# A change to a kernel

A Trainium2 kernel in Tile for eight cores. Each change is traced through the code before it is run; then its result is given, and at the end why.

## The inputs

From the reference program:

~~~python
kernel_name = 'mk_flamingo_gated_d1_seqx_r4_2591c2'
~~~

The reference program's inputs, by name, type and shape, before any split over the cores:

~~~text
x: bfloat16 [16, 256, 256]
ctx_1024: bfloat16 [16, 256, 256]
g_xattn: bfloat16 [1]
g_ffn: bfloat16 [1]
L0_xattn_Wq: bfloat16 [256, 256]
L0_xattn_bq: bfloat16 [256]
L0_xattn_Wk: bfloat16 [256, 256]
L0_xattn_bk: bfloat16 [256]
L0_xattn_Wv: bfloat16 [256, 256]
L0_xattn_bv: bfloat16 [256]
L0_xattn_Wo: bfloat16 [256, 256]
L0_xattn_bo: bfloat16 [256]
L0_ffn_Wr: bfloat16 [256, 8]
L0_ffn_br: bfloat16 [8]
L0_ffn_W1: bfloat16 [8, 256, 1024]
L0_ffn_b1: bfloat16 [8, 1024]
L0_ffn_W2: bfloat16 [8, 1024, 256]
L0_ffn_b2: bfloat16 [8, 256]
~~~

## The kernel

This version passes the check below.

~~~python
from concourse import mybir, bass
from concourse.masks import make_identity
from concourse.libnrt import PhysicalAddress, logical_to_physical_core_id
from concourse.kernels.custom_comms.operand import get_peer_info
BF = mybir.dt.bfloat16
F32 = mybir.dt.float32
I32 = mybir.dt.int32
U32 = mybir.dt.uint32
ACT = mybir.ActivationFunctionType
OP = mybir.AluOpType
AX = mybir.AxisListType
NU = 6
NT = 12
NCH = 4
def input_shard_spec():
    s = (("core_a", "core_b", "hbm"), None, None)
    return {"x": s, "ctx_1024": s}
def peer(arm, r):
    l = arm.logical - arm.logical % 8 + r
    return PhysicalAddress.from_phys(logical_to_physical_core_id(l, arm.pa.node_id), arm.pa.node_id)
def kernel(tc, ins, outs):
    nc = tc.nc
    V, S, G, T = nc.vector, nc.scalar, nc.gpsimd, nc.tensor
    with (
        tc.sbuf_pool(name="cst", bufs=1) as cp,
        tc.sbuf_pool(name="E", bufs=1) as ep,
        tc.sbuf_pool(name="wrk", bufs=2) as wp,
        tc.sbuf_pool(name="hbuf", bufs=3) as hp,
        tc.psum_pool(name="pH", bufs=2) as pH,
        tc.psum_pool(name="pM", bufs=2) as pM,
    ):
        pools = {}
        pS_cm = tc.psum_pool(name="pS", bufs=2)
        pools["S"] = pS_cm.__enter__()
        def big(name):
            return pools["S"].tile([128, 2, 512], F32, name=name, tag="S")
        def pg(name):
            return pools["G"].tile([128, 512], F32, name=name, tag="G")
        def ph(name, dt=F32):
            return pH.tile([128, 512 if dt == F32 else 1024], dt, name=name, tag="H")
        def pm(name, dt=F32):
            return pM.tile([128, 512 if dt == F32 else 1024], dt, name=name, tag="M")
        def ct(shape, dt, name):
            return cp.tile(shape, dt, name=name)
        ENG = mybir.EngineType
        sched = tc.manual_schedule(engines={ENG.PE, ENG.Activation, ENG.DVE, ENG.Pool, ENG.SP})
        sched.__enter__()
        warm = ct([128, 1], F32, "warm")
        V.memset(warm[:], 0.0)
        S.activation(warm[:], warm[:], ACT.Sqrt)
        zer = ct([128, 512], BF, "zer")
        V.memset(zer[:], 0.0)
        eps = ct([128, 1], F32, "eps")
        nh = ct([128, 2, 1], F32, "nh")
        V.memset(nh[:], -0.5)
        V.memset(eps[:], 1e-5)
        xin, cin = ins["x"], ins["ctx_1024"]
        x_sb = [ct([128, 2, 256], BF, "x_sb%d" % b) for b in range(2)]
        c_sb = [ct([128, 2, 256], BF, "c_sb%d" % b) for b in range(2)]
        W = {n: ct([128, 2, 256], BF, n) for n in ("Wq", "Wk", "Wv", "Wo")}
        def ldw(eng, n):
            eng.dma_start(out=W[n][:], in_=ins["L0_xattn_" + n][:, :].rearrange("(c p) n -> p c n", p=128))
        def ldx(eng, t, src, b):
            eng.dma_start(out=t[b][:], in_=src[b].rearrange("(h p) d -> p h d", p=128))
        brow = ct([4, 128], BF, "brow")
        gg = ct([128, 2], BF, "gg")
        bo = ct([1, 256], BF, "bo")
        Wr = ct([128, 2, 8], BF, "Wr")
        br = ct([128, 8], BF, "br")
        b1n = ct([8, 1024], BF, "b1n")
        b2n = ct([128, 256], BF, "b2n")
        G.memset(b2n[:], 0.0)
        ldx(nc.sync, x_sb, xin, 0)
        ldx(nc.scalar, c_sb, cin, 0)
        ldw(nc.scalar, "Wk")
        ldw(nc.sync, "Wq")
        ldw(nc.sync, "Wv")
        ldx(nc.sync, c_sb, cin, 1)
        ldx(nc.sync, x_sb, xin, 1)
        ldw(nc.sync, "Wo")
        W1 = ct([128, 8, 2, 1024], BF, "W1")
        W2 = ct([128, 8, 8, 256], BF, "W2")
        for e in range(8):
            nc.sync.dma_start(out=W1[:, e], in_=ins["L0_ffn_W1"][e].rearrange("(c p) h -> p c h", p=128))
            nc.sync.dma_start(out=W2[:, e], in_=ins["L0_ffn_W2"][e].rearrange("(c p) d -> p c d", p=128))
        ident = ct([128, 128], BF, "ident")
        ut = ct([128, 128], BF, "ut")
        pidx = ct([128, 1], I32, "pidx")
        io128i = ct([128, 128], I32, "io128i")
        G.memset(ident[:], 0.0)
        G.affine_select(out=ident[:], in_=ident[:], compare_op=OP.not_equal, fill=1.0, base=0, pattern=[[-1, 128]], channel_multiplier=1)
        G.iota(pidx[:], pattern=[[0, 1]], base=0, channel_multiplier=1)
        G.iota(io128i[:], pattern=[[1, 128]], base=0, channel_multiplier=0)
        G.memset(ut[:], 0.0)
        G.affine_select(out=ut[:], in_=ut[:], compare_op=OP.is_ge, fill=1.0, base=0, pattern=[[-1, 128]], channel_multiplier=1)
        nc.gpsimd.dma_start(out=brow[0:2, :], in_=ins["L0_xattn_bq"][:].rearrange("(a b) -> a b", a=2))
        nc.gpsimd.dma_start(out=brow[2:4, :], in_=ins["L0_xattn_bv"][:].rearrange("(a b) -> a b", a=2))
        nc.gpsimd.dma_start(out=gg[:, 0:1], in_=ins["g_xattn"][:].unsqueeze(0).broadcast_to([128, 1]))
        nc.gpsimd.dma_start(out=gg[:, 1:2], in_=ins["g_ffn"][:].unsqueeze(0).broadcast_to([128, 1]))
        nc.gpsimd.dma_start(out=bo[:], in_=ins["L0_xattn_bo"][:].unsqueeze(0))
        nc.gpsimd.dma_start(out=Wr[:], in_=ins["L0_ffn_Wr"][:, :].rearrange("(c p) n -> p c n", p=128))
        nc.gpsimd.dma_start(out=br[:], in_=ins["L0_ffn_br"][:].unsqueeze(0).broadcast_to([128, 8]))
        nc.gpsimd.dma_start(out=b1n[:], in_=ins["L0_ffn_b1"][:, :])
        nc.gpsimd.dma_start(out=b2n[0:8, :], in_=ins["L0_ffn_b2"][:, :])
        iom = ct([128, 128, 8], BF, "iom")
        io64 = ct([128, 64, NU], BF, "io64")
        G.tensor_scalar(iom[:], io128i[:].unsqueeze(2).broadcast_to([128, 128, 8]), -256.0, None, OP.add)
        G.tensor_copy(io64[:], io128i[:, 0:64].unsqueeze(2).broadcast_to([128, 64, NU]))
        pm16 = ct([128, 2], F32, "pm16")
        half = ct([128, 1], I32, "half")
        bqk = ct([128, 2], F32, "bqk")
        bvT = ct([128, 2], BF, "bvT")
        tbo = ct([128, 2, 256], BF, "tbo")
        row0 = ct([128, 128], BF, "row0")
        tboT = ct([128, 2], F32, "tboT")
        csn = ct([128, 8], F32, "csn")
        def consts1():
            V.tensor_single_scalar(half[:], pidx[:], 16, op=OP.bitwise_and)
            V.tensor_scalar(pm16[:, 1:2], half[:], 1.0 / 16, None, OP.mult)
            V.tensor_scalar(pm16[:, 0:1], pm16[:, 1:2], -1.0, 1.0, OP.mult, OP.add)
        def biases1():
            tpb = ph("tpb", BF)
            T.transpose(tpb[:, 0:4], brow[:], ident[0:4, 0:4])
            V.tensor_copy(bqk[:], tpb[:, 0:2])
            V.tensor_copy(bvT[:], tpb[:, 2:4])
        def biases2():
            p = ph("tbop")
            for k in range(2):
                T.matmul(p[0:1, 0:256], bvT[:, k:k + 1], W["Wo"][:, k], start=k == 0, stop=False)
            T.matmul(p[0:1, 0:256], ones[0:1, 0:1], bo[:], start=False, stop=True)
            for k in range(2):
                T.matmul(p[:, 256:264], ones[:], Wr[:, k], start=k == 0, stop=k == 1)
            for dk in range(2):
                ds_ = slice(dk * 128, dk * 128 + 128)
                for k in range(2):
                    T.matmul(p[:, 272 + dk:273 + dk], W["Wo"][:, k, ds_], bvT[:, k:k + 1], start=k == 0, stop=False)
                T.matmul(p[:, 272 + dk:273 + dk], bo[0:1, ds_], ones[0:1, 0:1], start=False, stop=True)
            V.tensor_scalar(tbo[0:1], p[0:1, 0:256].unsqueeze(1).broadcast_to([1, 2, 256]), tg[0:1, 0:1], None, OP.mult)
            V.tensor_scalar(csn[:], p[:, 256:264], -1.0, None, OP.mult)
            V.tensor_scalar(tboT[:], p[:, 272:274], tg[:, 0:1], None, OP.mult)
        def ln_stats(src, name):
            st = wp.tile([128, 2, 6], F32, name=name + "st", tag="st")
            mv = wp.tile([128, 2, 2], F32, name=name + "mv", tag="mv")
            for i in range(2):
                V.bn_stats(st[:, i], src(i))
            for i in range(2):
                V.bn_aggr(mv[:, i], st[:, i])
            return mv
        def ln_rstd(mv, name):
            t = wp.tile([128, 2, 1], F32, name=name + "t", tag="nt")
            z = wp.tile([128, 2, 1], F32, name=name + "z", tag="nz")
            a = wp.tile([128, 2, 1], F32, name=name + "a", tag="na")
            y = wp.tile([128, 2, 1], F32, name=name + "y", tag="ny")
            V.tensor_scalar(t[:], mv[:, :, 1:2], 1e-5, None, OP.add)
            if name == "l2":
                G.tensor_tensor(y[:], t[:], nh[:], OP.pow)
                yield y
                return
            V.tensor_scalar(y[:].bitcast(I32), t[:].bitcast(I32), -0.5, 1597463007.0, OP.mult, OP.add)
            V.tensor_scalar(z[:], t[:], -0.5, None, OP.mult)
            yield y
            for _ in range(2):
                V.tensor_tensor(a[:], y[:], y[:], OP.mult)
                yield y
                V.tensor_tensor(a[:], a[:], z[:], OP.mult)
                yield y
                V.scalar_tensor_tensor(y[:], a[:], 1.5, y[:], OP.add, OP.mult)
                yield y
        cT = [ct([128, 2, 256], BF, "cT%d" % b) for b in range(2)]
        xnb = ct([128, 2, 256], BF, "xnb")
        xnT = [ct([128, 2, 256], BF, "xnT%d" % b) for b in range(2)]
        qT = [ct([128, 2, 256], BF, "qT%d" % b) for b in range(2)]
        kT = [ct([128, 2, 2, 256], BF, "kT%d" % b) for b in range(2)]
        vp = [ct([128, 2, 16, 17], BF, "vp%d" % b) for b in range(2)]
        def tr_in(src):
            tp = ph("tp", BF)
            for k in range(2):
                for i in range(2):
                    T.transpose(tp[:, k * 256 + i * 128:k * 256 + i * 128 + 128], src[:, i, k * 128:k * 128 + 128], ident[:])
            return tp
        def evac(eng, dst, src):
            if eng is S:
                S.copy(dst, src)
            else:
                eng.tensor_copy(dst, src)
        def mmk(b, w, src, p):
            for m in range(2):
                for k in range(2):
                    T.matmul(p[m], W[w][:, k, m * 128:m * 128 + 128], src[b][:, k], start=k == 0, stop=k == 1)
        def evk(b, m, p, act):
            for par in range(2):
                if act:
                    S.activation(kT[b][:, par, m], p[m], ACT.Copy, scale=pm16[:, par:par + 1])
                else:
                    V.tensor_scalar(kT[b][:, par, m], p[m], pm16[:, par:par + 1], None, OP.mult)
        def evk2(b, pt, act):
            for par in range(2):
                o = kT[b][:, par].rearrange("p m t -> p (m t)")
                if act:
                    S.activation(o, pt, ACT.Copy, scale=pm16[:, par:par + 1])
                else:
                    V.tensor_scalar(o, pt, pm16[:, par:par + 1], None, OP.mult)
        def evq(b, m, p):
            V.tensor_scalar(qT[b][:, m], p[m], bqk[:, m:m + 1], None, OP.add)
        def mmv(b):
            p = ph("vps")
            for i in range(2):
                for k in range(2):
                    T.matmul(p[:, i * 256:i * 256 + 256], cT[b][:, k, i * 128:i * 128 + 128], W["Wv"][:, k], start=k == 0, stop=k == 1)
            return p
        def evv(b, p):
            V.tensor_scalar(vp[b][:, :, :, 0:16], p[:].rearrange("p (i h d) -> p i h d", i=2, d=16), tg[:, 0:1], None, OP.mult)
        def xnorm(b, mv1, rs1):
            xn = xnb
            for i in range(2):
                V.tensor_scalar(xn[:, i], x_sb[b][:, i], mv1[:, i, 0:1], rs1[:, i], OP.subtract, OP.mult)
            return xn
        E = [ep.tile([128, 2, 16, 256], BF, name="E%d" % b, tag="E%d" % b) for b in range(2)]
        spare = []
        def dm(n=2):
            for _ in range(n):
                T.matmul(spare[-1], zer[:, 0:128], zer[:, 0:240], start=True, stop=True)
        def score_tile(b, g, kc, nd=2):
            m, rp = g // 2, g % 2
            sp = big("sp")
            if nd < 0:
                for i in range(-nd):
                    T.matmul(sp[:, i], zer[:, 0:128], zer[:], start=True, stop=True)
            else:
                dm(nd)
            for par in range(2):
                for j in range(2):
                    r = 32 * (2 * rp + j)
                    T.matmul(sp[:, j, par * 256:par * 256 + 256], kT[b][r:r + 32, par, m, kc * 128:kc * 128 + 128],
                             qT[b][r:r + 32, m, :], start=True, stop=True, tile_position=(r, 0))
            S.activation(E[b][:, kc, g * 4:g * 4 + 4, :].rearrange("p h q -> p (h q)"),
                         sp[:].rearrange("p a b -> p (a b)"), ACT.Exp, scale=0.25)
        def av(b, o3, h, hd):
            for kc in range(2):
                T.matmul(o3[h][:, hd], E[b][:, kc, hd, h * 128:h * 128 + 128], vp[b][:, kc, hd], start=kc == 0, stop=kc == 1)
        def av_tile():
            t = pm("avp")
            spare.append(t[:, 272:512])
            return t[:, 0:272].rearrange("p (h d) -> p h d", d=17)
        tg = ct([128, 2], F32, "tg")
        x2 = [ct([128, 2, 256], F32, "x2%d" % b) for b in range(2)]
        mine = [ct([128, 256], BF, "mine%d" % c) for c in range(4)]
        x2Tb = ct([128, 2, 256], F32, "x2Tb")
        rdall = ct([128, 64], F32, "rdall")
        flag = ct([1, 1], I32, "flag")
        fs = ct([1, 16], F32, "fs")
        fr = ct([1, 8, 16], F32, "fr")
        def attn_tail(b, o3, d, pt):
            aos = []
            tp = pt("aot", BF)
            xp = ph("x2p")
            T.matmul(xp[:], row0[:], tbo[:].rearrange("p a d -> p (a d)"), start=True, stop=False)
            T.matmul(xp[:], ident[:], x_sb[b][:].rearrange("p h d -> p (h d)"), start=False, stop=False)
            aT = wp.tile([128, 2, 2, 128], BF, name="aT", tag="aT")
            rd = rdall[:, 32 * b:32 * b + 32].rearrange("p (h n o) -> p h n o", h=2, o=1)
            for h in range(2):
                V.reciprocal(rd[:, h], o3[h][:, :, 16:17])
            for h in range(2):
                ao = wp.tile([128, 16, 16], BF, name="ao", tag="ao")
                V.tensor_tensor(ao[:], o3[h][:, :, 0:16], rd[:, h].broadcast_to([128, 16, 16]), OP.mult)
                aos.append(ao[:].rearrange("p h d -> p (h d)"))
            yield 1
            for h in range(2):
                for k in range(2):
                    T.transpose(tp[:, k * 256 + h * 128:k * 256 + h * 128 + 128], aos[h][:, k * 128:k * 128 + 128], ident[:])
            V.tensor_copy(aT[:].rearrange("p k h t -> p (k h t)"), tp[:, 0:512])
            yield 1
            def wo():
                for h in range(2):
                    for k in range(2):
                        T.matmul(xp[:, h * 256:h * 256 + 256], aT[:, k, h], W["Wo"][:, k], start=False, stop=h + k == 2)
            if b == 1:
                wo()
                xts = [pt("x2Tp")[:, 0:256], ph("x2Tq")[:, 0:256]]
            else:
                xt = pt("x2Tp")
                xts = [xt[:, 0:256], xt[:, 256:512]]
            for dk in range(2):
                o = xts[dk]
                ds_ = slice(dk * 128, dk * 128 + 128)
                for k in range(2):
                    T.matmul(o, W["Wo"][:, k, ds_], aT[:, k].rearrange("p h t -> p (h t)"), start=k == 0, stop=False)
                for h in range(2):
                    T.matmul(o[:, h * 128:h * 128 + 128], x_sb[b][:, h, ds_], ident[:], start=False, stop=h == 1)
            st = wp.tile([128, 2, 6], F32, name="l2st", tag="st")
            mv = wp.tile([128, 2, 2], F32, name="l2mv", tag="mv")
            x2T = x2Tb
            if b == 0:
                xs = x2Tb[:].rearrange("p k t -> p (k t)").bitcast(BF).rearrange("p (s k t) -> p s k t", s=2, k=2)
                for dk in range(2):
                    V.tensor_scalar(xs[:, 0, dk], xts[dk], tboT[:, dk:dk + 1], None, OP.add)
                for dk in range(2):
                    V.scalar_tensor_tensor(xs[:, 1, dk], xts[dk], tboT[:, dk:dk + 1], xs[:, 0, dk], OP.add, OP.subtract)
                x2T = xs
            else:
                for i in range(2):
                    V.bn_stats(st[:, i], xp[:, i * 256:i * 256 + 256])
                for dk in range(2):
                    S.activation(x2T[:, dk], xts[dk], ACT.Identity, bias=tboT[:, dk:dk + 1])
                S.copy(x2[b][:].rearrange("p h d -> p (h d)"), xp[:])
            yield 1
            if b == 0:
                wo()
                for i in range(2):
                    V.bn_stats(st[:, i], xp[:, i * 256:i * 256 + 256])
                S.copy(x2[b][:].rearrange("p h d -> p (h d)"), xp[:])
            for i in range(2):
                V.bn_aggr(mv[:, i], st[:, i])
            yield 1
            for rs in ln_rstd(mv, "l2"):
                pass
            d["mv"], d["x2T"], d["rs"] = mv, x2T, rs
            yield 1
        UO = ct([128, 512], BF, "UO")
        ones = ct([128, 128], BF, "ones")
        U8 = ct([8, 3, 8], BF, "U8")
        io8 = ct([128, 8], U32, "io8")
        iof = ct([8, NT], F32, "iof")
        thr = ct([8, NU], F32, "thr")
        cB = ct([8, NT], F32, "cB")
        ecol = ct([8, 1], BF, "ecol")
        nbm = ct([128, 8, 8], F32, "nbm")
        def consts3():
            V.scalar_tensor_tensor(UO[:, 0:128], ident[:], -512.0, ut[:], OP.mult, OP.add)
            V.tensor_copy(io8[:], io128i[:, 0:8])
        def consts4():
            tp = ph("b1tp", BF)
            for c in range(8):
                T.transpose(tp[:, c * 8:c * 8 + 8], b1n[:, c * 128:c * 128 + 128], ident[0:8, 0:8])
            S.copy(nbm[:].rearrange("p c e -> p (c e)"), tp[:, 0:64])
        def consts5():
            G.tensor_copy(U8[:, 0], ut[0:8, 0:8])
            G.tensor_tensor(U8[:, 1], ut[0:8, 0:8], ident[0:8, 0:8], OP.add)
            G.tensor_scalar(U8[:, 2], ut[0:8, 0:8], 64.0, None, OP.mult)
            G.tensor_copy(iof[:], io128i[0:8, 0:NT])
            G.tensor_scalar(thr[:], iof[:, 0:NU], 64.0, 128.0, OP.mult, OP.add)
            G.tensor_scalar(cB[:], iof[:], -64.0, 640.0, OP.mult, OP.add)
            G.tensor_copy(ecol[:], pidx[0:8, :])
        Wrf = ct([128, 2, 8], F32, "Wrf")
        G.tensor_copy(Wrf[:], Wr[:])
        xh = [ct([128, 256], BF, "xh%d" % c) for c in range(4)]
        M = ct([128, 4, 2, 8], BF, "M")
        mx = ct([128, 4, 8], F32, "mx")
        P = [ct([128, 128, 8], BF, "P%d" % c) for c in range(4)]
        PU = ct([128, 4, 64, NU], BF, "PU")
        gt = [ct([128, 2, 8], BF, "gt%d" % b) for b in range(2)]
        gT = ct([128, 512], BF, "gT")
        G.memset(gT[:], 0.0)
        oh = ct([8, NT], BF, "oh")
        ui = ct([1, NT], I32, "ui")
        nbu = ct([128, 8, NT], F32, "nbu")
        wu = ct([128, 4, NT], BF, "wu")
        gu = ct([128, 4, NT], BF, "gu")
        xgq = [[ct([128, 512], BF, "xg%d%d" % (q, k)) for k in range(2)] for q in range(2)]
        xgu = [ct([128, 384], BF, "xgu%d" % k) for k in range(2)]
        GT = [ct([128, 8, 128], BF, "GT%d" % c) for c in range(4)]
        GU = [ct([128, 512], BF, "GU%d" % j) for j in range(3)]
        y = [ct([128, 256], BF, "y%d" % i) for i in range(11)]
        rkb = ct([8, 512], BF, "rkb")
        wmb = [ct([128, 2, 8], BF, "wm%d" % b) for b in range(2)]
        nub = ct([8, 1], BF, "nub")
        def logits(b, d):
            c0 = 2 * b
            mv, x2T, rs = d["mv"], d["x2T"], d["rs"]
            L = wp.tile([128, 2, 8], F32, name="L", tag="L")
            ix = wp.tile([128, 2, 8], U32, name="ix", tag="ix")
            lg = ph("lg")
            for h in range(2):
                if b == 0:
                    for i in range(4):
                        T.matmul(lg[:, h * 8:h * 8 + 8], x2T[:, i // 2, i % 2, h * 128:h * 128 + 128], Wr[:, i % 2], start=i == 0, stop=i == 3)
                else:
                    for k in range(2):
                        T.matmul(lg[:, h * 8:h * 8 + 8], x2T[:, k, h * 128:h * 128 + 128], Wrf[:, k], start=k == 0, stop=k == 1)
            yield 1
            for h in range(2):
                V.scalar_tensor_tensor(L[:, h], csn[:], mv[:, h, 0:1], lg[:, h * 8:h * 8 + 8], OP.mult, OP.add)
            for h in range(2):
                V.scalar_tensor_tensor(L[:, h], L[:, h], rs[:, h], br[:], OP.mult, OP.add)
            for h in range(2):
                V.max(mx[:, c0 + h], L[:, h])
            for h in range(2):
                V.max_index(ix[:, h], mx[:, c0 + h], L[:, h])
            V.tensor_tensor(M[:, c0:c0 + 2], io8[:].unsqueeze(1).unsqueeze(1).broadcast_to([128, 2, 2, 8]),
                            ix[:, :, 0:2].unsqueeze(3).broadcast_to([128, 2, 2, 8]), OP.is_equal)
            nmr = wp.tile([128, 2, 1], F32, name="nmr", tag="nmr")
            V.scalar_tensor_tensor(nmr[:], mv[:, :, 0:1], -1.0, rs[:], OP.mult, OP.mult)
            for h in range(2):
                if b == 1:
                    S.activation(xh[c0 + h][:], x2[b][:, h], ACT.Identity, scale=rs[:, h], bias=nmr[:, h])
                else:
                    G.tensor_scalar(xh[c0 + h][:], x2[b][:, h], mv[:, h, 0:1], rs[:, h], OP.subtract, OP.mult)
            yield 1
        def ranks(b):
            c0 = 2 * b
            wmt = ph("wmt")
            for h in range(2):
                o = wmt[:, h * 8:h * 8 + 8]
                for k in range(2):
                    T.matmul(o, UO[:, 0:128], M[:, c0 + h, k], start=k == 0, stop=c0 + h == 0 and k == 1)
                for c in range(c0 + h):
                    for k in range(2):
                        T.matmul(o, ones[:], M[:, c, k], start=False, stop=c == c0 + h - 1 and k == 1)
            yield 1
            wm = wmb[b]
            V.tensor_scalar(wm[:], wmt[:, 0:16].rearrange("p (h e) -> p h e", h=2), 256.0, None, OP.add)
            yield 1
            for q in range(2):
                es = slice(4 * q, 4 * q + 4)
                for h in range(2):
                    V.tensor_tensor(P[c0 + h][:, :, es], iom[:, :, es], wm[:, h, es].unsqueeze(1).broadcast_to([128, 128, 4]), OP.is_equal)
                    yield 1
        def gather_mm(gps, cs, qs=(0, 1), ks=(0, 1)):
            for q in qs:
                for k in ks:
                    for c in cs:
                        T.matmul(gps[q][k][:], xh[c][:, k * 128:k * 128 + 128], P[c][:, :, 4 * q:4 * q + 4].rearrange("p s e -> p e s"),
                                 start=c == 0, stop=c == 3)
        def gather_ev(gps, q):
            V.tensor_copy(xgq[q][0][:], gps[q][0][:])
            S.copy(xgq[q][1][:], gps[q][1][:])
        def tables():
            st = ph("stp")
            for c in range(4):
                for k in range(2):
                    T.matmul(st[0:8, 8:9], M[:, c, k], ones[:, 0:1], start=c + k == 0, stop=c + k == 4)
            yield 1
            cm = wp.tile([8, NU], F32, name="cm", tag="cm")
            V.tensor_scalar(cm[:], thr[:], st[0:8, 8:9], None, OP.is_lt)
            yield 1
            nu = wp.tile([8, 1], F32, name="nu", tag="nu")
            V.tensor_reduce(nu[:], cm[:], AX.X, OP.add)
            yield 1
            V.tensor_copy(nub[:], nu[:])
            yield 1
            for v in range(3):
                T.matmul(st[0:8, v:v + 1], U8[:, v], nub[:], start=True, stop=True)
            yield 1
            se = wp.tile([8, 3], F32, name="se", tag="se")
            V.tensor_copy(se[:], st[0:8, 0:3])
            lt = wp.tile([8, NT], F32, name="lt", tag="lt")
            V.tensor_scalar(lt[:], iof[:], se[:, 1:2], None, OP.is_lt)
            V.scalar_tensor_tensor(oh[:], iof[:], se[:, 0:1], lt[:], OP.is_ge, OP.mult)
            yield 1
            st2 = ph("stq")
            T.matmul(st2[0:1, 0:NT], ecol[:], oh[:], start=True, stop=True)
            V.tensor_copy(ui[:], st2[0:1, 0:NT])
            yield 1
            rk = ph("rk", BF)
            for c in range(4):
                T.transpose(rk[0:8, c * 128:c * 128 + 128], wmb[c // 2][:, c % 2], ident[:])
            B = wp.tile([8, NT], BF, name="B", tag="B")
            V.scalar_tensor_tensor(B[:], cB[:], se[:, 2:3], oh[:], OP.add, OP.mult)
            V.tensor_copy(rkb[:], rk[0:8, 0:512])
            yield 1
            yield 1
            for c in range(4):
                o = st2[:, 64 + c * NT:64 + (c + 1) * NT]
                T.matmul(o, rkb[:, c * 128:c * 128 + 128], oh[:], start=True, stop=False)
                T.matmul(o, ones[0:8, :], B[:], start=False, stop=True)
            for c in range(8):
                T.matmul(st2[:, 128 + c * NT:128 + c * NT + NT], b1n[:, c * 128:c * 128 + 128], oh[:], start=True, stop=True)
            V.tensor_scalar(wu[:], st2[:, 64:64 + 4 * NT].rearrange("p (h c) -> p h c", h=4), -512.0, None, OP.add)
            V.tensor_copy(nbu[:], st2[:, 128:128 + 8 * NT].rearrange("p (c u) -> p c u", u=NT))
            yield 1
        def fetch(u0, wub):
            for j in range(NU):
                r = nc.sync.value_load(ui[0:1, u0 + j:u0 + j + 1], min_val=0, max_val=7)
                nc.sync.dma_start(out=wub[j][:, 0:2048].rearrange("p (c h) -> p c h", c=2),
                                  in_=ins["L0_ffn_W1"][bass.ds(r, 1)].rearrange("o (c p) h -> p (o c) h", p=128))
                nc.sync.dma_start(out=wub[j][:, 2048:4096].rearrange("p (c d) -> p c d", c=8),
                                  in_=ins["L0_ffn_W2"][bass.ds(r, 1)].rearrange("o (c p) d -> p (o c) d", p=128))
        def unit_gather(u0):
            V.tensor_tensor(PU[:], io64[:].unsqueeze(1).broadcast_to([128, 4, 64, NU]),
                            wu[:, :, u0:u0 + NU].unsqueeze(2).broadcast_to([128, 4, 64, NU]), OP.is_equal)
            yield 1
            yield 1
            for k in range(2):
                gp = pm("gp")
                for c in range(4):
                    T.matmul(gp[:, 0:64 * NU], xh[c][:, k * 128:k * 128 + 128], PU[:, c].rearrange("p s e -> p e s"), start=c == 0, stop=c == 3)
                evac((V, S)[k], xgu[k][:], gp[:, 0:64 * NU])
                yield 1
        def gates(b):
            c0 = 2 * b
            cs = slice(c0, c0 + 2)
            dd = wp.tile([128, 2, 1], F32, name="dd", tag="dd")
            V.tensor_tensor(dd[:], mx[:, cs, 1:2], mx[:, cs, 0:1], OP.subtract)
            ee = wp.tile([128, 2, 1], F32, name="ee", tag="ee")
            S.activation(ee[:], dd[:], ACT.Exp)
            yield 1
            gk = wp.tile([128, 2, 2], F32, name="gk", tag="gk")
            V.tensor_scalar(gk[:, :, 0:1], ee[:], 1.0, None, OP.add)
            V.reciprocal(gk[:, :, 0:1], gk[:, :, 0:1])
            yield 1
            V.tensor_scalar(gk[:, :, 0:1], gk[:, :, 0:1], tg[:, 1:2], None, OP.mult)
            V.tensor_tensor(gk[:, :, 1:2], gk[:, :, 0:1], ee[:], OP.mult)
            yield 1
            gm = wp.tile([128, 2, 2, 8], F32, name="gm", tag="gm")
            V.tensor_tensor(gm[:], M[:, cs], gk[:].unsqueeze(3).broadcast_to([128, 2, 2, 8]), OP.mult)
            V.tensor_tensor(gt[b][:], gm[:, :, 0], gm[:, :, 1], OP.add)
            yield 1
        def pgate(cs):
            for c in cs:
                G.tensor_tensor(P[c][:], P[c][:], gt[c // 2][:, c % 2].unsqueeze(1).broadcast_to([128, 128, 8]), OP.mult)
        def gates2(u0=0):
            tpg = ph("tpg", BF)
            for c in range(4):
                T.transpose(tpg[0:8, c * 128:c * 128 + 128], gt[c // 2][:, c % 2], ident[:])
            S.copy(gT[0:8, :], tpg[0:8, 0:512])
            yield 1
            gp = ph("gup")
            for c in range(4):
                T.matmul(gp[:, c * NT:c * NT + NT], gT[0:8, c * 128:c * 128 + 128], oh[:], start=True, stop=True)
            S.copy(gu[:], gp[:, 0:4 * NT].rearrange("p (h c) -> p h c", h=4))
            pugate(u0)
            yield 1
        def pugate(u0):
            G.tensor_tensor(PU[:], PU[:], gu[:, :, u0:u0 + NU].unsqueeze(2).broadcast_to([128, 4, 64, NU]), OP.mult)
        def trans_main(cs):
            for c in cs:
                tp = ph("gtp", BF)
                for i in range(8):
                    T.transpose(tp[:, i * 128:i * 128 + 128], P[c][:, :, i], ident[:])
                S.copy(GT[c][:].rearrange("p i t -> p (i t)"), tp[:])
                yield 1
        def trans_unit():
            for j in range(NU // 2):
                tp = ph("gtp", BF)
                for c in range(4):
                    o = tp[:, c * 128:c * 128 + 128]
                    T.transpose(o[0:64], PU[:, c, :, 2 * j], ident[:])
                    T.transpose(o[64:128], PU[:, c, :, 2 * j + 1], ident[:], tile_position=(0, 64))
                S.copy(GU[j][:], tp[:, 0:512])
                yield 1
        def relu_bias(eng, dst, src, bias):
            for i, (d, x, bb) in enumerate(zip(dst, src, bias)):
                if eng is S:
                    S.activation(d, x, ACT.Relu, bias=bb)
                else:
                    V.tensor_scalar(d, x, bb, 0.0, OP.add, OP.max)
        def moe_main():
            pend = None
            for e in range(9):
                hs = None
                if e < 8:
                    hs = hp.tile([128, 8, 128], BF, name="hs", tag="hs128")
                    for q in range(2):
                        hps = pg("hps")
                        for i in range(4):
                            for k in range(2):
                                c = 4 * q + i
                                T.matmul(hps[:, i * 128:i * 128 + 128], W1[:, e, k, c * 128:c * 128 + 128],
                                         xgq[e // 4][k][:, e % 4 * 128:e % 4 * 128 + 128], start=k == 0, stop=k == 1)
                        relu_bias((V, S)[q], [hs[:, 4 * q + i] for i in range(4)], [hps[:, i * 128:i * 128 + 128] for i in range(4)],
                                  [nbm[:, 4 * q + i, e:e + 1] for i in range(4)])
                        if q == 0 and pend is not None:
                            yp = pm("yp")
                            for c in range(4):
                                T.matmul(yp[:, 0:256], pend[:, c], W2[:, e - 1, c], start=c == 0, stop=False)
                        yield 1
                if pend is not None:
                    if e == 8:
                        yp = pm("yp")
                    for c in range(4 if e < 8 else 0, 8):
                        T.matmul(yp[:, 0:256], pend[:, c], W2[:, e - 1, c], start=c == 0, stop=c == 7)
                    S.copy(y[e - 1][:], yp[:, 0:256])
                    yield 1
                pend = hs
        def moe_units(u0, wub):
            pend = None
            for j in range(NU // 2 + 1):
                hss = None
                if j < NU // 2:
                    hss = []
                    hst = hp.tile([128, 2, 8, 64], BF, name="hsu", tag="hs128")
                    for t in range(2):
                        u = 2 * j + t
                        hs = hst[:, t]
                        hps = pg("hps")
                        for c in range(8):
                            for k in range(2):
                                T.matmul(hps[:, c * 64:c * 64 + 64], wub[u][:, k * 1024 + c * 128:k * 1024 + c * 128 + 128],
                                         xgu[k][:, u * 64:u * 64 + 64], start=k == 0, stop=k == 1)
                        relu_bias((V, S)[t], [hs[:, c] for c in range(8)], [hps[:, c * 64:c * 64 + 64] for c in range(8)],
                                  [nbu[:, c, u0 + u:u0 + u + 1] for c in range(8)])
                        hss.append(hs)
                        yield 1
                if pend is not None:
                    yp = pm("yp")
                    for c in range(8):
                        for t in range(2):
                            kw = {"tile_position": (0, 64)} if t else {}
                            T.matmul(yp[64 * t:64 * t + 64, 0:256], pend[t][:, c], wub[2 * j - 2 + t][:, 2048 + c * 256:2304 + c * 256],
                                     start=c == 0, stop=c == 7, **kw)
                    S.copy(y[7 + j][:], yp[:, 0:256])
                    yield 1
                pend = hss
        def gtab(i, c):
            return GT[c][:, i] if i < 8 else GU[i - 8][:, c * 128:c * 128 + 128]
        def comb(c):
            op = pg("outp")
            o = op[:, 0:256]
            T.matmul(o, gT[:, c * 128:c * 128 + 128], b2n[:], start=True, stop=False)
            for i in range(11):
                T.matmul(o, gtab(i, c), y[i][:], start=False, stop=i == 10)
            V.tensor_tensor(mine[c][:], o, x2[c // 2][:, c % 2], OP.add)
        def guard():
            t1 = x2Tb[:, 0, 0:64]
            cn = wp.tile([128, 1], F32, name="gcn", tag="gcn")
            cb = wp.tile([128, 1], BF, name="gcb", tag="gcb")
            f1 = wp.tile([1, 1], F32, name="gf1", tag="gf1")
            V.tensor_scalar(t1, rdall[:], 1e-30, None, OP.is_ge)
            yield 1
            V.scalar_tensor_tensor(t1, rdall[:], 1e20, t1, OP.is_le, OP.mult)
            yield 1
            V.tensor_reduce(cn[:], t1, AX.X, OP.add)
            yield 1
            V.tensor_copy(cb[:], cn[:])
            yield 1
            yield 1
            fp = ph("gfp")
            T.matmul(fp[0:1, 0:1], cb[:], ones[:, 0:1], start=True, stop=True)
            T.matmul(fp[0:1, 1:2], nub[:], ones[0:8, 0:1], start=True, stop=True)
            yield 1
            V.tensor_scalar(f1[:], fp[0:1, 0:1], 8191.5, None, OP.is_lt)
            V.scalar_tensor_tensor(fs[:, 0:1], fp[0:1, 1:2], NU + 0.5, f1[:], OP.is_gt, OP.max)
            yield 1
        def exact_attention(b):
            E[b] = ep.tile([128, 2, 16, 256], BF, name="Ex%d" % b, tag="E%d" % b)
            o3 = [av_tile(), av_tile()]
            for g in range(4):
                for i in range(4):
                    hd = 4 * g + i
                    m, r, par = hd // 8, hd % 8 // 2, hd % 2
                    for h in range(2):
                        qp = ph("xs")
                        T.matmul(qp[:, 0:256], qT[b][32 * r:32 * r + 32, m, h * 128:h * 128 + 128], kT[b][32 * r:32 * r + 32, par, m, :],
                                 start=True, stop=True, tile_position=(32 * r, 0))
                        nm = wp.tile([128, 1], F32, name="nm", tag="nm")
                        V.tensor_reduce(nm[:], qp[:, 0:256], AX.X, OP.max)
                        V.tensor_scalar(nm[:], nm[:], -0.25, None, OP.mult)
                        ex = xnb[:, h]
                        S.activation(ex, qp[:, 0:256], ACT.Exp, bias=nm[:], scale=0.25)
                        tp = ph("xt", BF)
                        for kc in range(2):
                            T.transpose(tp[:, kc * 128:kc * 128 + 128], ex[:, kc * 128:kc * 128 + 128], ident[:])
                        V.tensor_copy(E[b][:, :, hd, h * 128:h * 128 + 128], tp[:, 0:256].rearrange("p (k q) -> p k q", k=2))
                AVb(b, o3, g)
            return o3
        def exact_path():
            for b in range(2):
                d = {}
                run(attn_tail(b, exact_attention(b), d, pm))
                run(logits(b, d))
                run(ranks(b))
                run(gates(b))
            gps = [[pg("gps"), pg("gps")], [pg("gps"), pg("gps")]]
            gather_mm(gps, (0, 1, 2, 3))
            gather_ev(gps, 0)
            gather_ev(gps, 1)
            run(tables())
            pgate((0, 1, 2, 3))
            run(moe_main())
            run(trans_main((0, 1, 2, 3)))
            for u0 in (NU, 0):
                wub = units_alloc()
                fetch(u0, wub)
                run(unit_gather(u0))
                run(gates2(u0))
                run(trans_unit())
                run(moe_units(u0, wub))
                if u0:
                    for c in range(4):
                        op = pg("outp")
                        for i in range(8, 11):
                            T.matmul(op[:, 0:256], gtab(i, c), y[i][:], start=i == 8, stop=i == 10)
                        V.tensor_tensor(x2[c // 2][:, c % 2], op[:, 0:256], x2[c // 2][:, c % 2], OP.add)
            for c in range(4):
                comb(c)
        wub2 = ct([128, 2, 4096], BF, "wub2")
        def units_alloc():
            w = []
            for b in range(2):
                t = ep.tile([128, 2, 4096], BF, name="wub%d" % b, tag="E%d" % b)
                w += [t[:, 0], t[:, 1]]
            return w + [wub2[:, 0], wub2[:, 1]]
        def run(g):
            for _ in g:
                pass
        def weave(a, b, na=1, nb=1):
            da = db = False
            while not (da and db):
                for _ in range(na):
                    if not da and next(a, 0) == 0:
                        da = True
                for _ in range(nb):
                    if not db and next(b, 0) == 0:
                        db = True
        def chain(*gs):
            for g in gs:
                for _ in g:
                    yield 1
        wps = pm("warmps")
        def dummy(n, t=wps):
            for _ in range(n):
                T.matmul(t[:, 0:512], zer[:, 0:128], zer[:], start=True, stop=True)
        consts1()
        consts5()
        V.memset(fs[:], 0.0)
        V.memset(ones[:], 1.0)
        for b in range(2):
            V.memset(vp[b][:, :, :, 16:17], 1.0)
        V.memset(UO[:, 128:512], 1.0)
        G.memset(tbo[:], 0.0)
        G.memset(row0[:], 0.0)
        G.memset(row0[0:1, :], 1.0)
        dummy(5)
        mv = ln_stats(lambda i: x_sb[0][:, i], "l1")
        tp = tr_in(c_sb[0])
        S.copy(cT[0][:].rearrange("p k t -> p (k t)"), tp[:, 0:512])
        sd = wp.tile([128, 2, 1], F32, name="sd", tag="sd")
        S.activation(sd[:], mv[:, :, 1:2], ACT.Sqrt, bias=eps[:])
        S.activation(warm[:], warm[:], ACT.Exp)
        rs = wp.tile([128, 2, 1], F32, name="rs0", tag="rs0")
        V.reciprocal(rs[:], sd[:])
        xn = xnorm(0, mv, rs)
        dummy(1)
        kt = big("kp")
        pk = [kt[:, m, 0:256] for m in range(2)]
        mmk(0, "Wk", cT, pk)
        for m in range(2):
            evk(0, m, pk, True)
        dummy(1)
        tp = tr_in(xn)
        V.tensor_copy(xnT[0][:].rearrange("p k t -> p (k t)"), tp[:, 0:512])
        biases1()
        dummy(1)
        qt = big("qp")
        pq = [qt[:, m, 0:256] for m in range(2)]
        mmk(0, "Wq", xnT, pq)
        for m in range(2):
            evq(0, m, pq)
        S.activation(tg[:, 0:1], gg[:, 0:1], ACT.Tanh)
        S.activation(tg[:, 1:2], gg[:, 1:2], ACT.Tanh)
        d0, d1 = {}, {}
        def AVb(b, o3, g):
            for hd in range(4 * g, 4 * g + 4):
                for h in range(2):
                    av(b, o3, h, hd)
        def halves(p):
            return [p[:, 0:256], p[:, 256:512]]
        spare.append(wps[:, 0:240])
        score_tile(0, 0, 0, 2)
        p = mmv(0)
        mv = ln_stats(lambda i: x_sb[1][:, i], "l1")
        evv(0, p)
        score_tile(0, 0, 1, 2)
        tp = tr_in(c_sb[1])
        V.tensor_copy(cT[1][:].rearrange("p k t -> p (k t)"), tp[:, 0:512])
        score_tile(0, 1, 0, 2)
        rg = ln_rstd(mv, "l1")
        for _ in range(3):
            rs = next(rg)
        pk = ph("kp1")
        mmk(1, "Wk", cT, halves(pk))
        evk2(1, pk[:], False)
        score_tile(0, 1, 1, 3)
        for rs in rg:
            pass
        xn = xnorm(1, mv, rs)
        o0 = [av_tile(), av_tile()]
        AVb(0, o0, 0)
        score_tile(0, 2, 0, 3)
        score_tile(0, 2, 1, 3)
        tp = tr_in(xn)
        V.tensor_copy(xnT[1][:].rearrange("p k t -> p (k t)"), tp[:, 0:512])
        AVb(0, o0, 1)
        score_tile(0, 3, 0, 2)
        pq = ph("qp1")
        mmk(1, "Wq", xnT, halves(pq))
        for m in range(2):
            evq(1, m, halves(pq))
        score_tile(0, 3, 1, 3)
        AVb(0, o0, 2)
        p = mmv(1)
        evv(1, p)
        score_tile(1, 0, 0, 4)
        biases2()
        consts3()
        score_tile(1, 0, 1, 3)
        AVb(0, o0, 3)
        t0 = attn_tail(0, o0, d0, ph)
        next(t0)
        score_tile(1, 1, 0, -1)
        o1 = [av_tile(), av_tile()]
        next(t0)
        score_tile(1, 1, 1, 3)
        next(t0)
        score_tile(1, 2, 0, 2)
        AVb(1, o1, 0)
        next(t0)
        score_tile(1, 2, 1, 2)
        next(t0)
        l0 = logits(0, d0)
        next(l0)
        AVb(1, o1, 1)
        score_tile(1, 3, 0, 4)
        next(l0)
        score_tile(1, 3, 1, 6)
        AVb(1, o1, 2)
        r0 = ranks(0)
        consts4()
        dm(1)
        next(r0)
        next(r0)
        next(r0)
        next(r0)
        dm(2)
        AVb(1, o1, 3)
        t1 = attn_tail(1, o1, d1, pm)
        next(t1)
        pS_cm.__exit__(None, None, None)
        pG_cm = tc.psum_pool(name="pG", bufs=4)
        pools["G"] = pG_cm.__enter__()
        gps = [[pg("gps"), pg("gps")], [pg("gps"), pg("gps")]]
        g0 = gates(0)
        next(g0)
        gather_mm(gps, (0, 1), (0,), (0,))
        next(t1)
        next(r0)
        next(r0)
        gather_mm(gps, (0, 1), (0,), (1,))
        next(t1)
        next(t1)
        next(t1)
        l1 = logits(1, d1)
        next(l1)
        gather_mm(gps, (0, 1), (1,))
        run(g0)
        pgate((0, 1))
        next(l1)
        fill = pm("fill")
        dummy(1, fill)
        r1 = ranks(1)
        next(r1)
        dummy(2, fill)
        next(r1)
        next(r1)
        next(r1)
        gather_mm(gps, (2, 3), (0,))
        next(r1)
        next(r1)
        gather_ev(gps, 0)
        tb = tables()
        next(tb)
        gather_mm(gps, (2, 3), (1,))
        next(tb)
        next(tb)
        next(tb)
        next(tb)
        tm = trans_main((0, 1))
        next(tm)
        next(tb)
        gather_ev(gps, 1)
        mm = moe_main()
        next(mm)
        next(tb)
        next(mm)
        wub = units_alloc()
        fetch(0, wub)
        next(tm)
        g1 = gates(1)
        next(g1)
        next(mm)
        next(g1)
        next(mm)
        next(g1)
        next(tb)
        run(g1)
        pgate((2, 3))
        weave(mm, chain(tb, unit_gather(0), gates2(), trans_main((2, 3)), trans_unit(), guard()), 1, 1)
        run(moe_units(0, wub))
        for c in range(4):
            comb(c)
        sched.__exit__(None, None, None)
        O = outs[0][:, :, :].rearrange("(r b) (h p) d -> p r (b h) d", r=8, p=128)
        def gather_out(flags):
            allt_ = ep.tile([128, 4, 8, 256], BF, name="allt", tag="E0")
            allt = [allt_[:, c] for c in range(4)]
            sh = [allt_[:]] + ([fr[:]] if flags else [])
            with tc.collective(replica_groups=[list(range(8))], sems=NCH + flags, shared_outs=sh) as cc:
                if flags:
                    cc.remote_dma_broadcast_einops(fr[:], fs[:], remote_sem=cc.sems[NCH], repeat="R p f -> S p R f")
                for arm in tc.SwitchCoreId([ENG.Pool, ENG.SP, ENG.Activation], n=512):
                    r = arm.logical % 8
                    tgt = peer(arm, 0)
                    if r == 0:
                        cc.wait_entry_barrier(synchronizes=[allt_[:]])
                        tot = sum(bin(get_peer_info(peer(arm, i), tgt).peer_dma_mask).count("1") for i in range(1, 8))
                        for c in range(NCH):
                            nc.gpsimd.dma_start(out=O[:, 0, c], in_=mine[c][:])
                        for c in range(NCH):
                            cc.wait_inc(cc.sems[c], tot, acquire=[allt[c]])
                            (nc.scalar if c % 2 else nc.sync).dma_start(out=O[:, 1:8, c], in_=allt[c][:, 1:8])
                        continue
                    pi = get_peer_info(arm.pa, tgt)
                    for c in range(NCH):
                        cc.remote_dma(allt[c][:, r], mine[c][:], remote_sem=cc.sems[c], pid=pi.peer_pid,
                                      routing_id=pi.peer_routing_id, dma_engine_mask=pi.peer_dma_mask)
                if flags:
                    cc.wait_inc(cc.sems[NCH], 16, acquire=[fr[:]])
        gather_out(1)
        V.tensor_reduce(flag[:], fr[:].rearrange("p r f -> p (r f)"), AX.X, OP.max)
        fv = nc.values_load(flag[0:1, 0:1], min_val=0, max_val=1)
        with tc.If(fv > 0, preferred_fallthrough_block=False):
            exact_path()
            gather_out(0)
        pG_cm.__exit__(None, None, None)
~~~

## The check

Each version is built for the chip and then run in the instruction-level simulator with its race detector on. The run must end, and the outputs must be finite and agree with the reference within bounds. A version can fail by a data race, a semaphore race, a deadlock, NaN or inf, wrong values, a read of memory that it has not written, or a refusal by the build. The simulator fills memory that was never written with NaN and refuses most reads of bytes that still belong to an earlier tile. Tile gives a tile its slot at its first write; tiles of one tag take their slots in the order in which the code first writes them, while other ready work may be reordered; a deadlock over slots is found when the kernel is built.

## Change 1, to the kernel above

~~~diff
--- before.py
+++ after.py
@@ -47,7 +47,7 @@
         sched.__enter__()
         warm = ct([128, 1], F32, "warm")
         V.memset(warm[:], 0.0)
-        S.activation(warm[:], warm[:], ACT.Sqrt)
+        S.activation(warm[:], warm[:], ACT.Exp)
         zer = ct([128, 512], BF, "zer")
         V.memset(zer[:], 0.0)
         eps = ct([128, 1], F32, "eps")
@@ -69,7 +69,6 @@
         br = ct([128, 8], BF, "br")
         b1n = ct([8, 1024], BF, "b1n")
         b2n = ct([128, 256], BF, "b2n")
-        G.memset(b2n[:], 0.0)
         ldx(nc.sync, x_sb, xin, 0)
         ldx(nc.scalar, c_sb, cin, 0)
         ldw(nc.scalar, "Wk")
@@ -95,17 +94,8 @@
         G.affine_select(out=ut[:], in_=ut[:], compare_op=OP.is_ge, fill=1.0, base=0, pattern=[[-1, 128]], channel_multiplier=1)
         nc.gpsimd.dma_start(out=brow[0:2, :], in_=ins["L0_xattn_bq"][:].rearrange("(a b) -> a b", a=2))
         nc.gpsimd.dma_start(out=brow[2:4, :], in_=ins["L0_xattn_bv"][:].rearrange("(a b) -> a b", a=2))
-        nc.gpsimd.dma_start(out=gg[:, 0:1], in_=ins["g_xattn"][:].unsqueeze(0).broadcast_to([128, 1]))
-        nc.gpsimd.dma_start(out=gg[:, 1:2], in_=ins["g_ffn"][:].unsqueeze(0).broadcast_to([128, 1]))
-        nc.gpsimd.dma_start(out=bo[:], in_=ins["L0_xattn_bo"][:].unsqueeze(0))
-        nc.gpsimd.dma_start(out=Wr[:], in_=ins["L0_ffn_Wr"][:, :].rearrange("(c p) n -> p c n", p=128))
-        nc.gpsimd.dma_start(out=br[:], in_=ins["L0_ffn_br"][:].unsqueeze(0).broadcast_to([128, 8]))
-        nc.gpsimd.dma_start(out=b1n[:], in_=ins["L0_ffn_b1"][:, :])
-        nc.gpsimd.dma_start(out=b2n[0:8, :], in_=ins["L0_ffn_b2"][:, :])
         iom = ct([128, 128, 8], BF, "iom")
         io64 = ct([128, 64, NU], BF, "io64")
-        G.tensor_scalar(iom[:], io128i[:].unsqueeze(2).broadcast_to([128, 128, 8]), -256.0, None, OP.add)
-        G.tensor_copy(io64[:], io128i[:, 0:64].unsqueeze(2).broadcast_to([128, 64, NU]))
         pm16 = ct([128, 2], F32, "pm16")
         half = ct([128, 1], I32, "half")
         bqk = ct([128, 2], F32, "bqk")
@@ -342,7 +332,6 @@
             G.tensor_scalar(cB[:], iof[:], -64.0, 640.0, OP.mult, OP.add)
             G.tensor_copy(ecol[:], pidx[0:8, :])
         Wrf = ct([128, 2, 8], F32, "Wrf")
-        G.tensor_copy(Wrf[:], Wr[:])
         xh = [ct([128, 256], BF, "xh%d" % c) for c in range(4)]
         M = ct([128, 4, 2, 8], BF, "M")
         mx = ct([128, 4, 8], F32, "mx")
@@ -350,7 +339,6 @@
         PU = ct([128, 4, 64, NU], BF, "PU")
         gt = [ct([128, 2, 8], BF, "gt%d" % b) for b in range(2)]
         gT = ct([128, 512], BF, "gT")
-        G.memset(gT[:], 0.0)
         oh = ct([8, NT], BF, "oh")
         ui = ct([1, NT], I32, "ui")
         nbu = ct([128, 8, NT], F32, "nbu")
@@ -711,24 +699,35 @@
             for _ in range(n):
                 T.matmul(t[:, 0:512], zer[:, 0:128], zer[:], start=True, stop=True)
         consts1()
-        consts5()
         V.memset(fs[:], 0.0)
         V.memset(ones[:], 1.0)
         for b in range(2):
             V.memset(vp[b][:, :, :, 16:17], 1.0)
         V.memset(UO[:, 128:512], 1.0)
-        G.memset(tbo[:], 0.0)
-        G.memset(row0[:], 0.0)
-        G.memset(row0[0:1, :], 1.0)
         dummy(5)
         mv = ln_stats(lambda i: x_sb[0][:, i], "l1")
         tp = tr_in(c_sb[0])
         S.copy(cT[0][:].rearrange("p k t -> p (k t)"), tp[:, 0:512])
-        sd = wp.tile([128, 2, 1], F32, name="sd", tag="sd")
-        S.activation(sd[:], mv[:, :, 1:2], ACT.Sqrt, bias=eps[:])
-        S.activation(warm[:], warm[:], ACT.Exp)
         rs = wp.tile([128, 2, 1], F32, name="rs0", tag="rs0")
-        V.reciprocal(rs[:], sd[:])
+        te = wp.tile([128, 2, 1], F32, name="te0", tag="te0")
+        V.tensor_scalar(te[:], mv[:, :, 1:2], 1e-5, None, OP.add)
+        G.tensor_tensor(rs[:], te[:], nh[:], OP.pow)
+        nc.gpsimd.dma_start(out=gg[:, 0:1], in_=ins["g_xattn"][:].unsqueeze(0).broadcast_to([128, 1]))
+        nc.gpsimd.dma_start(out=gg[:, 1:2], in_=ins["g_ffn"][:].unsqueeze(0).broadcast_to([128, 1]))
+        nc.gpsimd.dma_start(out=bo[:], in_=ins["L0_xattn_bo"][:].unsqueeze(0))
+        nc.gpsimd.dma_start(out=Wr[:], in_=ins["L0_ffn_Wr"][:, :].rearrange("(c p) n -> p c n", p=128))
+        nc.gpsimd.dma_start(out=br[:], in_=ins["L0_ffn_br"][:].unsqueeze(0).broadcast_to([128, 8]))
+        nc.gpsimd.dma_start(out=b1n[:], in_=ins["L0_ffn_b1"][:, :])
+        G.memset(b2n[:], 0.0)
+        nc.gpsimd.dma_start(out=b2n[0:8, :], in_=ins["L0_ffn_b2"][:, :])
+        G.tensor_scalar(iom[:], io128i[:].unsqueeze(2).broadcast_to([128, 128, 8]), -256.0, None, OP.add)
+        G.tensor_copy(io64[:], io128i[:, 0:64].unsqueeze(2).broadcast_to([128, 64, NU]))
+        G.tensor_copy(Wrf[:], Wr[:])
+        G.memset(gT[:], 0.0)
+        G.memset(tbo[:], 0.0)
+        G.memset(row0[:], 0.0)
+        G.memset(row0[0:1, :], 1.0)
+        consts5()
         xn = xnorm(0, mv, rs)
         dummy(1)
         kt = big("kp")
@@ -805,23 +804,24 @@
         score_tile(1, 2, 0, 2)
         AVb(1, o1, 0)
         next(t0)
-        score_tile(1, 2, 1, 2)
         next(t0)
         l0 = logits(0, d0)
         next(l0)
+        score_tile(1, 2, 1, 2)
+        next(l0)
         AVb(1, o1, 1)
         score_tile(1, 3, 0, 4)
-        next(l0)
-        score_tile(1, 3, 1, 6)
-        AVb(1, o1, 2)
         r0 = ranks(0)
-        consts4()
-        dm(1)
         next(r0)
         next(r0)
         next(r0)
         next(r0)
-        dm(2)
+        score_tile(1, 3, 1, 6)
+        AVb(1, o1, 2)
+        next(r0)
+        next(r0)
+        consts4()
+        dm(3)
         AVb(1, o1, 3)
         t1 = attn_tail(1, o1, d1, pm)
         next(t1)
@@ -833,23 +833,23 @@
         next(g0)
         gather_mm(gps, (0, 1), (0,), (0,))
         next(t1)
-        next(r0)
-        next(r0)
         gather_mm(gps, (0, 1), (0,), (1,))
+        run(g0)
         next(t1)
         next(t1)
         next(t1)
+        gather_mm(gps, (0, 1), (1,))
         l1 = logits(1, d1)
         next(l1)
-        gather_mm(gps, (0, 1), (1,))
-        run(g0)
         pgate((0, 1))
         next(l1)
+        tm = trans_main((0, 1))
         fill = pm("fill")
         dummy(1, fill)
         r1 = ranks(1)
         next(r1)
-        dummy(2, fill)
+        next(tm)
+        dummy(1, fill)
         next(r1)
         next(r1)
         next(r1)
@@ -864,8 +864,6 @@
         next(tb)
         next(tb)
         next(tb)
-        tm = trans_main((0, 1))
-        next(tm)
         next(tb)
         gather_ev(gps, 1)
         mm = moe_main()
~~~

### Trace

1. The diff's hunks in order.
   - h1: `warm` activation changes from Sqrt to Exp.
   - h2/h3: `b2n` memset, seven Pool DMAs (`gg` twice, `bo`, `Wr`, `br`, `b1n`, `b2n`), `iom` and `io64` leave the prologue.
   - h4/h5: `Wrf` copy and `gT` memset leave.
   - h6: Sqrt/reciprocal for `rs0` becomes V add plus Pool pow through `te0`; the removed Pool work and `consts5()` reappear after it.
   - h7: `score_tile(1,2,1)`, `logits(0)`, `ranks(0)`, `consts4` reordered (S, H tags).
   - h8: `run(g0)`, `gather_mm`, `logits(1)`, `trans_main` reordered (G, H, M tags).
   - h9: old first `next(tm)` removed.

2. Is the new `rs` complete and legal? `te` is [128,2,1] F32, written from `mv[:, :, 1:2]` by V. `nh` is [128,2,1] F32, filled by `V.memset(nh[:], -0.5)`. All operands of `G.tensor_tensor(..., OP.pow)` are SBUF tiles, so GpSimd's lack of PSUM access is not touched. The same form already serves "l2". (var+1e-5)^-0.5 is the former value. `sd` goes and `te0` comes at the same 8 bytes times two buffers, so space is unchanged. `eps` merely loses its reader.

3. Does any moved write now follow its first read?
   - `gg`: next read at `S.activation(tg...)`, after the block.
   - `bo`, `Wr`, `tbo`, `row0`: read in `biases2` or `attn_tail`, far below.
   - `br`, `Wrf`: `logits`. `b1n`: `consts4` and `tables`. `iom`: `ranks`. `io64`: `unit_gather`.
   - `gT`: `gates2`; rows 8 to 127 are still zeroed. `b2n`: memset precedes its DMA, read in `comb`.
   - `thr`, `U8`, `iof`, `cB`, `ecol`: `tables`.
   `brow` keeps its early loads for `biases1`, and `consts1` needs only `pidx`. None is read early.

4. Could Pool block in a cycle? The pow waits for V's `te`, which waits for `bn_aggr` and the SP load of `x_sb[0]`. Neither needs a later Pool item: `tr_in` needs `ident`, made before. V then waits for the pow in `xnorm`. The chain has one direction. `Wrf` waits only for a DMA issued above it.

5. Generator counts. `t0`: three nexts before `score_tile(1,2,0)`, two after `AVb(1,o1,0)`: five, so `d0["rs"]` is set before `logits(0)` runs. `l0`: two. `r0`: next 1 matmuls, 2 `wm`, 3 and 4 P[0], P[1] low experts, 5 and 6 the high experts; new code takes 4+2, as before. `t1`: 1+1+3 = 5 before `logits(1)`. `tm`: one early, one later. No stage is lost.

6. Does an AV read precede its score? `AVb(1,o1,1)` needs g=1, scored earlier. `AVb(1,o1,2)` needs (1,2,0) and (1,2,1), both above. `AVb(1,o1,3)` follows (1,3,1). The `dm` writes go to columns 272:512 of `o1[1]`; their `start=True` clears the bank's bits, but each AV pair kc=0,1 is issued back to back, so no partial sum is cut.

7. H slots, two. Order: x2p, aot, x2Tp, lg, wmt, b1tp, x2p(1), x2Tq, lg(1), wmt(1), gtp, stp. aot leaves at the `aT` copy, before x2Tp. lg needs x2Tp's readers (xs) or x2p's `S.copy`, both above. wmt is read at r0's second next, before b1tp. gtp is new beside wmt(1): lg(1) was consumed in the second `next(l1)`, so one slot is free; wmt(1) is read next. stp then takes it. No tile waits on a reader coded behind it.

8. Would the early `pgate((0, 1))` gate P before gathering? The gathers of chunks 0,1 for q=0,k=0, q=0,k=1 and q=1 all precede it in code, so Pool's write is a later WAR. The high halves of P exist since r0's sixth next, ahead of q=1.

9. `next(tm)` transposes P[0]: is it gated? `pgate` follows `run(g0)` (which fills `gt[0]`) and precedes `next(tm)`. PE waits for Pool, and Pool waits for V's gates and PE's earlier gathers, so it closes without a ring. GT[0] is written once in this path.

10. `run(g0)` before t1's third next: V needs `ee` from S, issued at `next(g0)`, independent of t1. `gps` banks hold open sums until chunks 2,3; each tile is one bank of its own, and fill (M) and gtp (H) lie elsewhere. `fill` takes an M slot after aot/x2Tp readers.

11. `x2Tb` is rewritten by t1 after both `logits(0)` nexts, ordered as WAR. `consts4` still fills `nbm` before `moe_main`.

12. Weighing: no fault found. The riskiest access is the early transpose of P[0], closed by `pgate((0, 1))` standing after every gather of chunks 0,1 and before `next(tm)`. The version is forecast to pass.

Verdict before the run: it passes the check (chance of passing: 90 in 100).

### Result

The version passed the check.

## Why change 1 passed

A near version read memory that it had not written, or went out of bounds:

~~~text
concourse.bass_interp.WorkerFailure: Worker process crashed during simulation: 1 (exit code 1), 2 (exit code 1), 3 (exit code 1), 4 (exit code 1), 5 (exit code 1), 6 (exit code 1), 7 (exit code 1), 8 (exit code 1)
Worker 1 raised RuntimeError: Attempt to read data for sbuf tensor Wr_137 (id: 21) accessed memory that's uninitialized
(The other workers' errors are in this exception's `raised`, and on stderr.)
~~~

From that version to this one:

~~~diff
--- before.py
+++ after.py
@@ -70,5 +70,4 @@
         b1n = ct([8, 1024], BF, "b1n")
         b2n = ct([128, 256], BF, "b2n")
-        G.memset(b2n[:], 0.0)
         ldx(nc.sync, x_sb, xin, 0)
         ldx(nc.scalar, c_sb, cin, 0)
@@ -334,5 +333,4 @@
             G.tensor_copy(ecol[:], pidx[0:8, :])
         Wrf = ct([128, 2, 8], F32, "Wrf")
-        G.tensor_copy(Wrf[:], Wr[:])
         xh = [ct([128, 256], BF, "xh%d" % c) for c in range(4)]
         M = ct([128, 4, 2, 8], BF, "M")
@@ -342,5 +340,4 @@
         gt = [ct([128, 2, 8], BF, "gt%d" % b) for b in range(2)]
         gT = ct([128, 512], BF, "gT")
-        G.memset(gT[:], 0.0)
         oh = ct([8, NT], BF, "oh")
         ui = ct([1, NT], I32, "ui")
@@ -703,5 +700,4 @@
                 T.matmul(t[:, 0:512], zer[:, 0:128], zer[:], start=True, stop=True)
         consts1()
-        consts5()
         V.memset(fs[:], 0.0)
         V.memset(ones[:], 1.0)
@@ -709,7 +705,4 @@
             V.memset(vp[b][:, :, :, 16:17], 1.0)
         V.memset(UO[:, 128:512], 1.0)
-        G.memset(tbo[:], 0.0)
-        G.memset(row0[:], 0.0)
-        G.memset(row0[0:1, :], 1.0)
         dummy(5)
         mv = ln_stats(lambda i: x_sb[0][:, i], "l1")
@@ -726,7 +719,14 @@
         nc.gpsimd.dma_start(out=br[:], in_=ins["L0_ffn_br"][:].unsqueeze(0).broadcast_to([128, 8]))
         nc.gpsimd.dma_start(out=b1n[:], in_=ins["L0_ffn_b1"][:, :])
+        G.memset(b2n[:], 0.0)
         nc.gpsimd.dma_start(out=b2n[0:8, :], in_=ins["L0_ffn_b2"][:, :])
         G.tensor_scalar(iom[:], io128i[:].unsqueeze(2).broadcast_to([128, 128, 8]), -256.0, None, OP.add)
         G.tensor_copy(io64[:], io128i[:, 0:64].unsqueeze(2).broadcast_to([128, 64, NU]))
+        G.tensor_copy(Wrf[:], Wr[:])
+        G.memset(gT[:], 0.0)
+        G.memset(tbo[:], 0.0)
+        G.memset(row0[:], 0.0)
+        G.memset(row0[0:1, :], 1.0)
+        consts5()
         xn = xnorm(0, mv, rs)
         dummy(1)
~~~

The easiest place to break is `G.tensor_copy(Wrf[:], Wr[:])`. The change moves the DMA that fills `Wr` from the prologue to a place below the `rs0` pow. A copy left beside `Wrf = ct([128, 2, 8], F32, "Wrf")` would then stand above the only writer of `Wr`.

The passing version issues `nc.gpsimd.dma_start(out=Wr[:], ...)` first and the copy after it in the same block. The copy therefore takes a read-after-write dependency on the load, and `logits(1, d1)` reads a filled `Wrf`.

The near version shows what this order prevents. It kept the copy at the declaration. All eight workers crashed, and the one error printed, worker 1's, says that `Wr_137` "accessed memory that's uninitialized". The message names the tensor but not the reader; the code settles it, since this copy is the only read of `Wr` above the load: the other uses, in `biases2` and `logits`, come after it. The differing lines remove the copy above and add it below the load.

The deciding rule comes from the code's order and the message: a read written above the only write gets no wait for it.

The other moved fills keep their order too: `G.memset(b2n[:], 0.0)` still precedes the `b2n` load, and `tbo` is zeroed before `biases2` writes its first row.

On a chip. No chip run of this version is shown, and a pass in the simulator leaves that open.

The trace in hindsight. The forecast was right. Steps 3 and 4 decide it: step 3 finds no moved write after its first read, and step 4 says "`Wrf` waits only for a DMA issued above it", which is the order the near version lacked. Step 12 names the transpose of `P[0]` as the riskiest access; the near run points to the `Wrf` copy, which the trace settled in one clause.

Step 3 is wrong on one point: it says that `Wr` is read "in `biases2` or `attn_tail`, far below", but its first read is the `Wrf` copy in the same moved block, and `logits(0, d0)` reads it too. Step 4 makes up for the copy.

The pass settles, for the simulator, the doubts over H slots (step 7), the early `pgate((0, 1))` (step 8) and the earlier `run(g0)` (step 10). The guarded branch's `exact_path()` is not traced in any step, and nothing printed shows whether the run entered it.

To carry over. When a load is moved down in a kernel whose waits follow the written order, find each instruction that reads its target, including small dtype copies beside a tile's declaration, and check that it now stands below the load.
